# A change to a kernel

A Trainium2 kernel in raw Bass. Each change is traced through the code before it is run; then its result is given, and at the end why.

## The inputs

From the reference program:

~~~python
kernel_name = 'mk_perceiver_d2_seqx_r2_5acb4f'
~~~

The reference program's inputs, by name, type and shape:

~~~text
x: float32 [32, 32, 512]
ctx_1024: float32 [32, 257, 512]
L0_xattn_Wq: float32 [512, 512]
L0_xattn_bq: float32 [512]
L0_xattn_Wk: float32 [512, 512]
L0_xattn_bk: float32 [512]
L0_xattn_Wv: float32 [512, 512]
L0_xattn_bv: float32 [512]
L0_xattn_Wo: float32 [512, 512]
L0_xattn_bo: float32 [512]
L0_attn_Wq: float32 [512, 512]
L0_attn_Wk: float32 [512, 512]
L0_attn_Wv: float32 [512, 512]
L0_attn_gate_w: float32 [512, 512]
L0_attn_gate_b: float32 [512]
L0_attn_p_w: float32 [512, 512]
L0_attn_p_b: float32 [512]
L0_attn_out_w: float32 [512, 512]
L0_attn_out_b: float32 [512]
L0_attn_clock_w: float32 [512, 16]
L0_attn_clock_b: float32 [16]
L0_attn_ln1_g: float32 [512]
L0_attn_ln1_b: float32 [512]
L0_attn_ln2_g: float32 [512]
L0_attn_ln2_b: float32 [512]
L0_attn_mlp_w1: float32 [512, 2048]
L0_attn_mlp_b1: float32 [2048]
L0_attn_mlp_w2: float32 [2048, 512]
L0_attn_mlp_b2: float32 [512]
L0_ffn_Wg: float32 [512, 2048]
L0_ffn_bg: float32 [2048]
L0_ffn_Wu: float32 [512, 2048]
L0_ffn_bu: float32 [2048]
L0_ffn_Wd: float32 [2048, 512]
L0_ffn_bd: float32 [512]
L0_ffn_Wq: float32 [512, 512]
L0_ffn_keys: float32 [4, 64, 2, 64]
L0_ffn_down_embed: float32 [2048, 512]
L0_ffn_up_embed: float32 [2048, 512]
L1_xattn_ln_g: float32 [512]
L1_xattn_ln_b: float32 [512]
L1_xattn_Wq: float32 [512, 1024]
L1_xattn_Wkv: float32 [512, 2048]
L1_xattn_Wm: float32 [512, 1024]
L1_xattn_Wo: float32 [1024, 512]
L1_xattn_bo: float32 [512]
L1_attn_A: float32 [128]
L1_attn_Wb: float32 [512, 128]
L1_attn_bb: float32 [128]
L1_attn_Wc: float32 [128, 512]
L1_attn_bc: float32 [512]
L1_attn_Wd: float32 [512, 512]
L1_attn_bd: float32 [512]
L1_attn_Wdelta: float32 [512, 128]
L1_attn_bdelta: float32 [128]
L1_ffn_fast_b: float32 [16, 16]
L1_ffn_w_fc: float32 [2048, 512]
L1_ffn_w_proj: float32 [512, 2048]
L1_ffn_u: float32 [2048, 16]
L1_ffn_v: float32 [16, 512]
L1_ffn_gate: float32 []
~~~

## The kernel

This version passes the check below. Parts that the changes do not touch are left out, as marked.

~~~python
import numpy as np
import concourse.bass as bass
from concourse import mybir
from contextlib import ExitStack
B, L, D = 32, 32, 512
N = B * L
M = 257
KT_ = D // 128
TT = N // 128
C2 = N // 512
F = 2048
NQ = F // 512
TOPK = int(2 * np.log(L))
NKEYS, NEXP, PH = 64, 2048, 4
HD1, H1 = 64, 16
INNER = HD1 * H1
CT = 256
NCH, CB = N // CT, CT // L
OT1 = INNER // 128
EPS = 1e-5
# ... lines 21 to 61 left out
TABLE_AT, at = {}, 0
# ... lines 63 to 71 left out
COLUMN_AT, at = {}, 0
# ... lines 73 to 76 left out
def perceiver(nc, dram, out):
# ... lines 78 to 81 left out
    AX = mybir.AxisListType
    ctx = ExitStack()
    with ctx:
# ... lines 85 to 90 left out
        def tab(name, rows=128):
            a, n = TABLE_AT[name]
            return consts[0:rows, a:a + n]
        def col(name, i=0, rows=128):
            a = COLUMN_AT[name] + i
            return cols[0:rows, a:a + 1]
        XT = sb("XT", [128, 4, N])
        small = sb("small", [128, 64])
# ... lines 99 to 101 left out
        PIECES = 8
        with ExitStack() as until_last:
            def shared(name, shape):
                return until_last.enter_context(nc.sbuf_tensor(name, shape, f32))
# ... lines 106 to 109 left out
            RN = 17640
            R = shared("R", [128, RN])
        def over(n):
            until_last.enter_context(nc.sbuf_tensor(f"skip{len(skips)}", [128, n], f32))
            skips.append(n)
        skips = []
        with ExitStack() as until_last:
            def part(name, shape):
                return until_last.enter_context(nc.sbuf_tensor(name, shape, f32r))
# ... lines 119 to 125 left out
        with ExitStack() as until_last:
            def shared_r(name, shape):
                return until_last.enter_context(nc.sbuf_tensor(name, shape, f32r))
            over(2048)
            ctl = shared_r("ctl", [128, 4, 2, 256])
            over(4096 + 4096)
            wmh = shared_r("wmh", [128, 2, 4, 512])
            over(4 * 2048)
            wml = shared_r("wml", [128, 2, 4, 512])
            over(RN - 2048)
            cth = shared_r("cth", [128, 4, 2, 256])
# ... lines 137 to 139 left out
        def region(spec, base=R, limit=RN):
# ... lines 141 to 152 left out
        banks = [ctx.enter_context(nc.psum_tensor(f"bank{i}", [128, 512], f32)) for i in range(8)]
        act_bank_full, act_bank_free = sem("act_bank_full"), sem("act_bank_free")
        dve_bank_full, dve_bank_free = sem("dve_bank_full"), sem("dve_bank_free")
        slot_full = [sem(f"slot_full{i}") for i in range(6)]
# ... lines 157 to 166 left out
        ln_sq, ln_out, ln_gain = sem("ln_sq"), sem("ln_out"), sem("ln_gain")
        out_stored = sem("out_stored")
        S = {n: sem(n) for n in (
# ... lines 170 to 176 stand in the diff
            def __init__(self, banks):
                self.banks, self.at, self.n = banks, {}, 0
            def new(self, key):
# ... lines 180 to 183 left out
        UA, UV = Units(banks[0:4]), Units(banks[4:8])
        loads, slot_of, load_no, uses = [], {}, {}, [0] * 6
        turn = [0]
        def plan(name, src, slots=None):
            if slots is None:
                s = turn[0] % 6
                turn[0] += 1
            else:
                s = slots
            uses[s] += 1
            slot_of[name], load_no[name] = s, uses[s]
            loads.append((name, s, src))
        def rows4(w, r0=0, c0=0, nc_=512):
            return dram[w][r0:r0 + 512, c0:c0 + nc_].rearrange("(k p) n -> p k n", p=128)
        for n_, w in (("aq", "L0_xattn_Wq"), ("ak", "L0_xattn_Wk"), ("av", "L0_xattn_Wv"), ("ao", "L0_xattn_Wo"),
                      ("bv", "L0_attn_Wv"), ("bq", "L0_attn_Wq"), ("bk", "L0_attn_Wk"), ("bg", "L0_attn_gate_w"),
                      ("bp", "L0_attn_p_w"), ("bo", "L0_attn_out_w")):
# ... lines 201 to 224 left out
        for j in range(-1, NQ + 1):
            if j + 1 < NQ:
                plan(("ce", j + 1), rows4("downT", 0, 512 * j + 512), next(expert_slots))
            if j >= 1:
                plan(("cf", j - 1), rows4("L0_ffn_up_embed", 512 * j - 512), next(expert_slots))
# ... lines 230 to 241 stand in the diff
        plan("ed", rows4("L1_attn_Wd"))
        last_loads = [("ff", 0)] + [("fa", j) for j in range(NQ)] + [("fp", 0)]
        for j in range(1, NQ):
            last_loads += [("ff", j), ("fp", j)]
        raw_no = {name: i for i, name in enumerate(last_loads)}
        piece_used = {}
        released = {}
        def W(name):
            return arena[:, slot_of[name], :, :]
# ... lines 251 to 257 left out
        RL = region([("sq", (2, 2048)), ("r1", (2, 512)), ("r2", (2, 512))])
# ... lines 259 to 263 left out
                     ("t8", (PH, 8)), ("na", (2, PH, 8)), ("z", (1, 4)), ("rz", (1, 4)), ("ge", (PH, 8)), ("rs", (PH, 8)),
                     ("sd", (8, 64)), ("sel", (PH, 64))])
        RT = RC
# ... lines 267 to 282 stand in the diff
        RE = region([("dl", (1, N)), ("bb", (1, N)), ("z", (2, N)), ("t", (2, N)), ("reset", (1, N)), ("hh", (1, N)),
                     ("wc", (1, 512))])
        RE["sh"] = R[:, 13544:13544 + N].rearrange("p (b l) -> p b l", l=L)
        RF = region([("vT", (4, 16)), ("fb", (1, 16)), ("uT", (1, F)), ("z", (1, N)), ("z2", (1, N)),
                     ("half", (1, 512)), ("s", (1, 512)), ("sp", (1, 512)), ("ru", (1, 512)), ("diag", (1, 128)),
# ... lines 288 to 300 left out
        def normed(eng, l, c):
            if LNS[l]["g"]:
                eng.wait_ge(ln_gain, C2 * sum(1 for m in LNS[:l] if m["g"]) + c + 1)
            else:
                eng.wait_ge(ln_out, C2 * l + c + 1)
        def ch(c):
            return slice(512 * c, 512 * c + 512)
        def cs(cc):
            return slice(CT * cc, CT * cc + CT)
        def tl(t):
            return slice(128 * t, 128 * t + 128)
        block = ctx.enter_context(nc.Block())
        @block.tensor
        def _(pe):
            stage = [0]
            mm = nc.tensor.matmul
# ... lines 317 to 320 left out
            def open_act(key):
                u = UA.new(key)
                if u >= 4:
                    pe.wait_ge(act_bank_free, u - 3)
                return UA.banks[u % 4]
            def open_dve(key):
                u = UV.new(key)
                if u >= 4:
                    pe.wait_ge(dve_bank_free, u - 3)
                return UV.banks[u % 4]
            def on_act(key):
                pe.wait_ge(act_bank_free, UA.at[key] + 1)
            def on_dve(key):
                pe.wait_ge(dve_bank_free, UV.at[key] + 1)
            def weight(name):
                pe.wait_ge(slot_full[slot_of[name]], 16 * load_no[name])
            def free_after_act(name):
                released[name] = (act_bank_full, UA.n)
            def free_after_dve(name):
                released[name] = (dve_bank_full, UV.n)
            def linear(bank, w, cols_, x, xc, more=False):
                for k in range(4):
                    last = mm(bank, w[:, k, cols_], x[:, k, xc], start=(k == 0), stop=(k == 3 and not more))
                return last
            def layernorm(l):
                for c in range(C2):
                    b = open_dve(("mean", l, c))
                    linear(b[:, :], tab("mean_ones").unsqueeze(1).to_broadcast([128, 4, 128]), slice(0, 128), LNS[l]["src"], ch(c)
                           ).then_inc(dve_bank_full, 1)
                for c in range(C2):
                    pe.wait_ge(ln_sq, 2 * l + c + 1)
                    b = open_act(("var", l, c))
                    sq = RL["sq"][:, c].rearrange("p (k n) -> p k n", k=4)
                    linear(b[:, :], tab("mean_ones").unsqueeze(1).to_broadcast([128, 4, 128]), slice(0, 128), sq, slice(0, 512)
                           ).then_inc(act_bank_full, 1)
# ... lines 356 to 546 left out
            for j in range(-1, NQ + 1):
# ... lines 548 to 551 left out
                for t in range(TT):
# ... lines 553 to 555 left out
                    if 0 <= j < NQ:
# ... lines 557 to 560 left out
                        last.then_inc(dve_bank_full, 1)
                    if j >= 1:
                        if t == 0:
                            on_dve(("pt", j - 1, TT - 1))
                        b = open_dve(("cf", j - 1, t))
                        linear(b[:, :], W(("cf", j - 1)), tl(t % 4), SJ[(j - 1) % 3], ch(t // 4)).then_inc(dve_bank_full, 1)
                if j + 1 < NQ:
                    free_after_act(("ce", j + 1))
# ... lines 569 to 655 stand in the diff
                    b = open_dve(("dw", cc, o))
                    for k in range(8):
                        last = mm(b[:, 0:CT], W(("dw", cc, k // 4))[:, k % 4, tl(o)], Q1[:, k, :], start=(k == 0), stop=(k == 7))
# ... lines 659 to 664 stand in the diff
            layernorm(4)
            weight("edb")
            pe.wait_ge(in_small, 64)
            for c in range(C2):
                normed(pe, 4, c)
                b = open_act(("dl", c))
                linear(b[:, :], W("edb"), slice(0, 128), Y, ch(c)).then_inc(act_bank_full, 1)
            for c in range(C2):
                b = open_dve(("bb", c))
                linear(b[:, :], W("edb"), slice(128, 256), Y, ch(c)).then_inc(dve_bank_full, 1)
# ... lines 675 to 749 left out
            def step(ins):
                ins.then_inc(step_sem, 1)
                steps[0] += 1
                eng.wait_ge(step_sem, steps[0])
# ... lines 754 to 757 left out
        def _(act):
            end_stage, step = common(act, act_step)
            fn = nc.scalar.activation
            def unit(key):
                u = UA.at[key]
                act.wait_ge(act_bank_full, u + 1)
                return UA.banks[u % 4]
            def copy_out(dst, src):
                fn(dst, src, ACT.Copy).then_inc(act_bank_free, 1)
            def vrow(key):
                act.wait_ge(dve_bank_free, UV.at[key] + 1)
# ... lines 769 to 789 left out
            def split_high(n):
                if n < len(pieces):
                    name, o = pieces[n]
                    if n >= PIECES:
                        act.wait_ge(*piece_used[n - PIECES])
                    act.wait_ge(slot_full[slot_of[name]], 16 * load_no[name])
                    fn(piece_high[:, n % PIECES], W(name)[:, :, tl(o)], ACT.Copy).then_inc(S["w_high"], 1)
# ... lines 797 to 921 left out
            for j in range(NQ):
                if j == 0:
                    act.wait_ge(dve_bank_full, UV.at[("cd", 3, C2 - 1, 3)] + 1)
                if j >= 3:
                    act.wait_ge(dve_bank_full, UV.at[("cf", j - 3, TT - 1)] + 1)
                for t in range(TT):
# ... lines 928 to 981 stand in the diff
            step(fn(small[:, 33:34], small[:, 32:33], ACT.Exp, scale=-1.0))
            fn(small[:, 34:35], small[:, 33:34], ACT.Ln, bias=tab("one")).then_inc(S["e_a"], 1)
            for c in range(C2):
                b = unit(("dl", c))
                fn(RE["z"][:, 0, ch(c)], b[:, :], ACT.Identity, bias=col("L1_attn_bdelta")).then_inc(act_bank_free, 1)
            act.wait_ge(act_bank_free, UA.at[("dl", C2 - 1)] + 1)
# ... lines 988 to 1040 left out
        def _(dve):
            end_stage, step = common(dve, dve_step)
            v = nc.vector
            def unit(key):
                u = UV.at[key]
                dve.wait_ge(dve_bank_full, u + 1)
                return UV.banks[u % 4]
            def on_act(key):
                dve.wait_ge(act_bank_free, UA.at[key] + 1)
# ... lines 1050 to 1055 left out
                    v.tensor_tensor(spec["dst"][:, :, ch(c)], spec["src"][:, :, ch(c)],
                                    b[:, :].unsqueeze(1).to_broadcast([128, 4, 512]), ALU.subtract).then_inc(dve_bank_free, 1)
# ... lines 1058 to 1065 left out
                    v.tensor_tensor(x, x, RL["r2"][:, c, :].unsqueeze(1).to_broadcast([128, 4, 512]), ALU.mult
                                    ).then_inc(ln_out, 1)
# ... lines 1068 to 1074 left out
            def split_low(n):
                if n < len(pieces):
                    name, o = pieces[n]
                    dve.wait_ge(S["w_high"], n + 1)
                    v.tensor_tensor(piece_low[:, n % PIECES], W(name)[:, :, tl(o)], piece_high[:, n % PIECES].bitcast(f32),
                                    ALU.subtract).then_inc(S["w_low"], 1)
# ... lines 1081 to 1087 left out
            v.tensor_copy(ident_r[:, :], tab("ident"))
# ... lines 1089 to 1154 left out
                    v.tensor_tensor(RB["ot"][:, o, tl(t)], b[:, 0:128], RB["den"][:, 0, :], ALU.mult
                                    ).then_inc(dve_bank_free, 1)
# ... lines 1157 to 1334 left out
            def weigh(j, t):
# ... lines 1336 to 1338 left out
                v.tensor_tensor(x, b[:, :].rearrange("p (e n) -> p e n", e=4), x, ALU.mult).then_inc(dve_bank_free, 1)
            for n in range(TT * (NQ + 1) + 1):
                if n < TT * NQ:
                    spread(n // TT, n % TT)
                if 1 <= n <= TT * NQ:
                    weigh((n - 1) // TT, (n - 1) % TT)
                if n > TT:
# ... lines 1346 to 1389 stand in the diff
                    x = XT[:, o, cs(cc)]
                    v.scalar_tensor_tensor(x, unit(("dw", cc, o))[:, 0:CT], col("L1_xattn_bo", o), x, ALU.add, ALU.add
                                           ).then_inc(dve_bank_free, 1)
# ... lines 1393 to 1429 left out
            def ternary(name, dst, scale, done):
# ... lines 1431 to 1435 left out
                half = RF["half"][:, 0, :].unsqueeze(1).to_broadcast([128, 4, 512])
                step(v.tensor_scalar(RF["half"][:, 0, :], scale, 0.5, None, ALU.mult))
# ... lines 1438 to 1440 left out
            def scale_of(key, dst, cols_at):
# ... lines 1442 to 1444 left out
                for o in range(4):
                    step(v.tensor_tensor_reduce(out=RF["diag"][:, 0, :], in0=dst[:, tl(o)], in1=tab("ident"), scale=1.0,
                                                scalar=0.0, op0=ALU.mult, op1=ALU.add,
                                                accum_out=small[:, cols_at + o:cols_at + o + 1]))
# ... lines 1449 to 1487 left out
        def _(pool):
# ... lines 1489 to 1527 left out
            for n in range(TT * NQ):
# ... lines 1529 to 1535 left out
                for h in range(PH // 2, PH):
                    T = RC["Tx"][:, t, h, 8 * j:8 * j + 8].unsqueeze(2).to_broadcast([128, 8, 64])
                    Ry = RC["Ry"][:, t, h, :].unsqueeze(1).to_broadcast([128, 8, 64])
                    a = 512 * (h - PH // 2)
# ... lines 1540 to 1564 stand in the diff
                pool.wait_ge(S["f_hi"], n + 1)
                g.tensor_tensor(RF["r"][:, n % 2, :], RF["r"][:, n % 2, :], RF["r"][:, n % 2, :], ALU.mult).then_inc(S["f_q"], 1)
            end_stage()
        @block.sync
        def _(sp):
            slot_last = {}
            def load(i):
                name, s_, src = loads[i]
                if s_ in slot_last:
                    sem_, val = released[slot_last[s_]]
                    sp.wait_ge(sem_, val)
                dst = arena[:, s_, :, :]
                if src.shape[2] != 512:
                    dst = dst[:, :, 0:src.shape[2]]
                sp.dma_start(dst, src).then_inc(slot_full[s_], 16)
                slot_last[s_] = name
# ... lines 1581 to 1610 left out
            sp.wait_ge(S["x_low"], C2)
            sp.dma_start(CWQ, rows4("L0_ffn_Wq")).then_inc(S["c_wq"], 16)
            load(first_split)
            load(first_split + 1)
            sp.wait_ge(ln_out, 3 * C2)
            sp.dma_start(RC["kb"], dram["key_blocks"]).then_inc(S["c_kb"], 16)
            for i in range(first_split + 2, D_FIRST):
# ... lines 1618 to 1643 stand in the diff
            sp.dma_start(RE["wc"][:, 0, :], dram["L1_attn_Wc"]).then_inc(in_small, 16)
            def load_raw(i):
                kind, j = last_loads[i]
                if i >= 2:
                    before = last_loads[i - 2]
                    if before[0] == "fa":
                        sp.wait_ge(S["f_abs"], MAGS.index(before) + 1)
                    else:
                        sp.wait_ge(S["f_wf" if before[0] == "ff" else "f_wp"], before[1] + 1)
                src = rows4("w_fcT", 0, 512 * j) if kind == "ff" else rows4("w_projT", 512 * j)
# ... lines 1654 to 1669 left out
def layouts(inputs):
# ... lines 1671 to 1680 left out
    for name, n in COLUMNS:
        at_ = COLUMN_AT[name]
# ... lines 1683 to 1691 left out
    keys = a["L0_ffn_keys"]
    kb = np.zeros((128, 4, 128), np.float32)
    for part in range(2):
# ... lines 1695 to 1706 left out
def kernel(**inputs):
# ... lines 1708 to 1712 left out
    dram = {k: nc.dram_tensor(f"in_{k}", v.shape, f32, kind="ExternalInput").ap() for k, v in arrays.items()}
    dram["scratch"] = nc.dram_tensor("scratch", (32, 2048), f32).ap()
# ... lines 1715 to 1718 left out
~~~

## The check

Each version is built for the chip and then run in the instruction-level simulator with its race detector on. The run must end, and the outputs must be finite and agree with the reference within bounds. A version can fail by a data race, a semaphore race, a deadlock, NaN or inf, wrong values, a read of memory that it has not written, or a refusal by the build. The simulator fills memory that was never written with NaN and refuses most reads of bytes that still belong to an earlier tile.

## Change 1, to the kernel above

~~~diff
--- before.py
+++ after.py
@@ -170,7 +170,7 @@
             "b_ckln", "b_clock", "b_gsp", "b_gcs", "b_gcp", "b_pdif", "b_pexp", "b_sq", "b_qk", "b_cos",
             "c_topin", "c_topexp", "c_p", "c_kb", "c_fac", "c_dense", "c_ee", "c_mul", "c_y", "c_wq",
             "w_high", "w_low", "x_high", "x_low", "h_high", "h_low",
-            "d_self", "d_qbd", "d_max", "d_ct", "d_chi", "d_clo", "d_whi", "d_wlo", "d_ct256", "d_probn",
+            "d_self", "d_zero", "d_max", "d_ct", "d_chi", "d_clo", "d_whi", "d_wlo", "d_ct256",
             "e_a", "e_sp", "e_cum", "e_exp", "e_hh", "f_abs", "f_wp", "f_wf", "f_yhi",
             "f_ylo", "f_used", "f_hi", "f_q", "f_lo")}
         class Units:
@@ -230,12 +230,17 @@
         D_FIRST = len(loads)
         for h in range(2):
             plan(("dm", h), rows4("L1_xattn_Wm", 0, 512 * h), 4 + h)
-        for cc in range(NCH):
-            for w, src, off in (("dq", "L1_xattn_Wq", 0), ("dk", "L1_xattn_Wkv", 0), ("dv", "L1_xattn_Wkv", INNER)):
-                for h in range(2):
-                    plan((w, cc, h), rows4(src, 0, off + 512 * h), h)
+        PROJ = {"dq": ("L1_xattn_Wq", 0), "dk": ("L1_xattn_Wkv", 0), "dv": ("L1_xattn_Wkv", INNER)}
+        def plan_d(w, cc):
             for h in range(2):
-                plan(("dw", cc, h), rows4("L1_xattn_Wo", 512 * h), h)
+                src = rows4("L1_xattn_Wo", 512 * h) if w == "dw" else rows4(PROJ[w][0], 0, PROJ[w][1] + 512 * h)
+                plan((w, cc, h), src, h)
+        for w in ("dq", "dk", "dv"):
+            plan_d(w, 0)
+        for cc in range(1, NCH):
+            for w, of in (("dk", cc), ("dv", cc), ("dw", cc - 1), ("dq", cc)):
+                plan_d(w, of)
+        plan_d("dw", NCH - 1)
         E_FIRST = len(loads)
         turn[0] = 0
         plan("edb", dram["L1_delta_b"].rearrange("(k p) n -> p k n", p=128))
@@ -267,16 +272,23 @@
         CWQ = XN[:, 2:4].rearrange("p a b -> p (a b)").rearrange("p (k n) -> p k n", k=4)
         hid_raw = R[:, 16384:16384 + 1024].rearrange("p (i n) -> p i n", i=2)
         SJ = [H[:, 0], H[:, 1], XN]
-        RD = region([("kt", (8, 2, 322)), ("vt", (2, 3, 1024)), ("ct", (4, 514)), ("m256", (8, 32)), ("c256", (4, 32)), ("qbd", (2, 512))],
-                    limit=RN - 2048)
-        RDa = region([("p", (8, 289)), ("pt", (4, 384))],
+        RD = region([("kt", (8, 2, 322)), ("tail", (8, 128)), ("vt", (4, 1024)), ("vtail", (1, 1024)), ("ct", (4, 512)),
+                     ("pt", (4, 512))], limit=RN - 2048)
+        RDa = region([("p", (4, 612)), ("ptail", (1, 512)), ("aot", (2, 256)), ("m256", (8, 32)), ("c256", (4, 32))],
                      base=arena[:, 2:4, :, :].rearrange("p s a b -> p (s a b)"), limit=4096)
+        LND = dict(sq=RD["vt"].rearrange("p a b -> p (a b)").rearrange("p (c n) -> p c n", c=2), r2=RD["pt"])
         gate_buf, p_buf = [H[:, 1, 0, :], H[:, 1, 3, :]], [H[:, 1, 1, :], RB["p2"][:, 0, :]]
         EE = RC["sim"].rearrange("p t n -> p (t n)").rearrange("p (i n) -> p i n", i=2)
         TR = RC["s"].rearrange("p i n -> p (i n)").rearrange("p (i n) -> p i n", i=2)
         kt = RD["kt"]
-        qbd = [RD["qbd"][:, i].rearrange("p (o c) -> p o c", o=8) for i in range(2)]
-        ct = RD["ct"].rearrange("p k (b m) -> p k b m", b=2)[:, :, :, 0:256]
+        ct = RD["ct"].rearrange("p k (b m) -> p k b m", b=2)
+        keys = kt.rearrange("p o i m -> p o (i m)")
+        def batch_keys(bb):
+            return keys[:, :, 289 * (bb % 2):289 * (bb % 2) + 289]
+        def probs(bb, g, a, n):
+            at_ = 320 * (bb % 2) + (a + 33 if bb % 2 else a)
+            return RDa["p"][:, g, at_:at_ + n]
+        tail = RD["tail"].rearrange("p o (i m) -> p o i m", i=2)
         Q1 = Y[:, 0:2].rearrange("p a b -> p (a b)").rearrange("p (o t) -> p o t", o=8)
         K1 = H[:, 0, 0:2].rearrange("p a b -> p (a b)").rearrange("p (o t) -> p o t", o=8)
         V1 = H[:, 0, 2:4].rearrange("p a b -> p (a b)").rearrange("p (o t) -> p o t", o=8)
@@ -569,87 +581,141 @@
                 if j >= 1:
                     free_after_dve(("cf", j - 1))
             end_stage()
-            layernorm(3)
-            def pv_group(b, bb, g):
-                on_dve(("ptr", bb, g))
-                if g == 0:
-                    on_act(("vt", bb, 2, 1))
-                    on_dve(("vt", bb, 2, 0))
-                for x in range(2):
-                    o = 2 * g + x
-                    for blk, n in ((0, 128), (1, 128), (2, 33)):
-                        last = mm(b[:, 64 * o:64 * o + 64], RD["vt"][0:n, bb % 2, blk, tl(o)],
-                                  RDa["pt"][0:n, g, 128 * blk + 64 * x:128 * blk + 64 * x + 64],
-                                  start=(blk == 0), stop=(blk == 2))
-                return last
+            def memory(pr, units):
+                pe.wait_ge(S["d_clo"], pr + 1)
+                for o in units:
+                    b = open_dve(("mem", pr, o)) if o < 2 else open_act(("mem", pr, o))
+                    for k in range(4):
+                        wh, wl = wmh[:, o // 4, k, tl(o % 4)], wml[:, o // 4, k, tl(o % 4)]
+                        for n_, (w_, c_) in enumerate(((wh, cth), (wh, ctl), (wl, cth))):
+                            last = mm(b[:, :].rearrange("p (a c) -> p a c", a=2), w_, c_[:, k, :, :],
+                                      start=(k == 0 and n_ == 0), stop=(k == 3 and n_ == 2))
+                    last.then_inc(dve_bank_full if o < 2 else act_bank_full, 1)
+            def projections(cc, names):
+                for w in names:
+                    for o in range(OT1):
+                        weight((w, cc, o // 4))
+                        b = open_act((w, cc, o))
+                        linear(b[:, 0:CT], W((w, cc, o // 4)), tl(o % 4), XN, cs(cc)).then_inc(act_bank_full, 1)
+                        free_after_act((w, cc, o // 4))
+            def value_blocks(bb, blk, half, on_act_):
+                b, full = (open_act(("vt", bb, blk, half)), act_bank_full) if on_act_ else (open_dve(("vt", bb, blk, half)), dve_bank_full)
+                for o in range(4):
+                    last = nc.tensor.transpose(b[:, tl(o)], kt[:, 4 * half + o, bb % 2, 128 * blk:128 * blk + 128], tab("ident"))
+                last.then_inc(full, 1)
+            def attention_scores(bb):
+                tk = slice(32 * (bb % CB), 32 * (bb % CB) + 32)
+                for half in range(2):
+                    two = [open_act(("sc", bb, 2 * half + par)) for par in range(2)]
+                    for c in range(4):
+                        for par in range(2):
+                            rows = slice(64 * par, 64 * par + 64)
+                            last = mm(two[par][32 * c:32 * c + 32, 0:289], Q1[rows, 4 * half + c, tk],
+                                      batch_keys(bb)[rows, 4 * half + c, :], start=True, stop=True, tile_position=(64 * par, 32 * c))
+                            if c == 3:
+                                last.then_inc(act_bank_full, 1)
+            def out_rows(pr):
+                on_dve(("pv", 2 * pr + 1))
+                b = open_act(("ot", pr))
+                for i in range(2):
+                    for half in range(2):
+                        last = nc.tensor.transpose(b[:, tl(2 * i + half)], RDa["aot"][:, i, tl(half)], tab("ident"))
+                last.then_inc(act_bank_full, 1)
+            def prob_blocks(bb):
+                on_act(("sc", bb, 3))
+                for blk in range(2):
+                    b = open_dve(("prT", bb, blk))
+                    for g in range(4):
+                        last = nc.tensor.transpose(b[:, tl(g)], probs(bb, g, 128 * blk, 128), tab("ident"))
+                    last.then_inc(dve_bank_full, 1)
+            def prob_tail(pr):
+                b = open_dve(("ptail", pr))
+                for g in range(4):
+                    last = nc.tensor.transpose(b[:, tl(g)], RDa["p"][:, g, 256:384], tab("ident"))
+                last.then_inc(dve_bank_full, 1)
+            def weighted(bb):
+                i = bb % 2
+                on_dve(("ptail", bb // 2))
+                on_act(("vt", bb - i, 1, 0))
+                b = open_dve(("pv", bb))
+                def part(lhs, rhs, first, row, stop):
+                    for g in range(4):
+                        for c in range(4):
+                            a = 128 * (4 * (g // 2) + c) + 64 * (g % 2)
+                            last = mm(b[32 * c:32 * c + 32, 64 * g:64 * g + 64], lhs[:, 128 * g + 32 * c:128 * g + 32 * c + 32],
+                                      rhs[:, a:a + 64], start=(first and g == 0), stop=stop, tile_position=(row, 32 * c),
+                                      skip_group_check=True)
+                    return last
+                part(RD["pt"][:, 2 * i], RD["vt"][:, 2 * i], True, 0, False)
+                part(RD["pt"][:, 2 * i + 1], RD["vt"][:, 2 * i + 1], False, 0, False)
+                part(RDa["ptail"][64 * i:64 * i + 33, 0], RD["vtail"][64 * i:64 * i + 33, 0], False, 64 * i, True
+                     ).then_inc(dve_bank_full, 1)
+            for c in range(C2):
+                b = open_dve(("mean", 3, c))
+                linear(b[:, :], tab("mean_ones").unsqueeze(1).to_broadcast([128, 4, 128]), slice(0, 128), XT, ch(c)
+                       ).then_inc(dve_bank_full, 1)
+            pe.wait_ge(S["d_wlo"], 2)
+            memory(0, range(0, 4))
+            for c in range(C2):
+                pe.wait_ge(ln_sq, 2 * 3 + c + 1)
+                b = open_act(("var", 3, c))
+                linear(b[:, :], tab("mean_ones").unsqueeze(1).to_broadcast([128, 4, 128]), slice(0, 128),
+                       LND["sq"][:, c].rearrange("p (k n) -> p k n", k=4), slice(0, 512)).then_inc(act_bank_full, 1)
+            memory(0, range(4, 8))
             pe.wait_ge(S["d_ct256"], 16)
             weight(("dm", 0))
             weight(("dm", 1))
             b = open_act("m256")
             for o in range(OT1):
                 for k in range(4):
-                    last = mm(b[:, 32 * o:32 * o + 32], W(("dm", o // 4))[:, k, tl(o % 4)], RD["c256"][:, k, :],
+                    last = mm(b[:, 32 * o:32 * o + 32], W(("dm", o // 4))[:, k, tl(o % 4)], RDa["c256"][:, k, :],
                               start=(k == 0), stop=(k == 3))
             last.then_inc(act_bank_full, 1)
-            def memory(pr):
-                pe.wait_ge(S["d_clo"], pr + 1)
-                for o in range(OT1):
-                    b = open_act(("mem", pr, o))
-                    for k in range(4):
-                        wh, wl = wmh[:, o // 4, k, tl(o % 4)], wml[:, o // 4, k, tl(o % 4)]
-                        for n_, (w_, c_) in enumerate(((wh, cth), (wh, ctl), (wl, cth))):
-                            last = mm(b[:, :].rearrange("p (a c) -> p a c", a=2), w_, c_[:, k, :, :],
-                                      start=(k == 0 and n_ == 0), stop=(k == 3 and n_ == 2))
-                    last.then_inc(act_bank_full, 1)
+            normed(pe, 3, 0)
+            projections(0, ("dq", "dk", "dv"))
             for cc in range(NCH):
-                normed(pe, 3, cc * CT // 512)
-                for w in ("dq", "dk", "dv"):
-                    for o in range(OT1):
-                        weight((w, cc, o // 4))
-                        b = open_act((w, cc, o))
-                        linear(b[:, 0:CT], W((w, cc, o // 4)), tl(o % 4), XN, cs(cc)).then_inc(act_bank_full, 1)
-                        free_after_act((w, cc, o // 4))
-                if cc == 0:
-                    pe.wait_ge(S["d_wlo"], 2)
-                    memory(0)
                 for pr in range(CB // 2 * cc, CB // 2 * (cc + 1)):
+                    b0, b1 = 2 * pr, 2 * pr + 1
+                    on_dve(("mem", pr, 1))
                     on_act(("mem", pr, OT1 - 1))
-                    for i in range(2):
-                        bb = 2 * pr + i
-                        pe.wait_ge(S["d_self"], bb + 1)
-                        for blk, (a, n) in enumerate(((0, 128), (128, 128), (289, 33))):
-                            for half, (open_, full) in enumerate(((open_dve, dve_bank_full), (open_act, act_bank_full))):
-                                b = open_(("vt", bb, blk, half))
-                                for o in range(4):
-                                    last = nc.tensor.transpose(b[0:n, tl(o)], kt[:, 4 * half + o, i, a:a + n], tab("ident"))
-                                last.then_inc(full, 1)
-                        pe.wait_ge(S["d_qbd"], bb + 1)
-                        for g in range(4):
-                            b = open_act(("sc", bb, g))
-                            for x in range(2):
-                                last = mm(b[64 * x:64 * x + 64, 0:289], qbd[bb % 2][:, 2 * g + x, :],
-                                          kt[:, 2 * g + x, i, 0:289], start=True, stop=True, tile_position=(0, 64 * x))
-                            last.then_inc(act_bank_full, 1)
-                    if pr + 1 < B // 2:
-                        memory(pr + 1)
-                    steps_ = [(2 * pr + i, g) for i in range(2) for g in range(4)]
-                    for n_ in range(10):
-                        if n_ < 8:
-                            bb, g = steps_[n_]
-                            pe.wait_ge(S["d_probn"], 4 * bb + g + 1)
-                            pr_t = RDa["p"][:, 4 * (bb % 2) + g, :]
-                            b = open_dve(("ptr", bb, g))
-                            nc.tensor.transpose(b[:, 0:128], pr_t[:, 0:128], tab("ident"))
-                            nc.tensor.transpose(b[:, 128:256], pr_t[:, 128:256], tab("ident"))
-                            nc.tensor.transpose(b[0:33, 256:384], pr_t[:, 256:289], tab("ident")).then_inc(dve_bank_full, 1)
-                        if n_ >= 2:
-                            bb, g = steps_[n_ - 2]
-                            if g == 0:
-                                bo_ = open_act(("pvd", bb))
-                            last = pv_group(bo_, bb, g)
-                            if g == 3:
-                                last.then_inc(act_bank_full, 1)
-                on_act(("pvd", CB * cc + CB - 1))
+                    for blk in range(2):
+                        for half in range(2):
+                            value_blocks(b0, blk, half, half == 0)
+                    on_act((("dv", cc, OT1 - 1)))
+                    pe.wait_ge(S["d_self"], pr + 1)
+                    attention_scores(b0)
+                    for blk in range(2):
+                        for half in range(2):
+                            value_blocks(b1, blk, half, False)
+                    for half in range(2):
+                        b = open_dve(("vtail", pr, half))
+                        for o in range(4):
+                            last = nc.tensor.transpose(b[:, tl(o)], RD["tail"][:, 4 * half + o, :], tab("ident"))
+                        last.then_inc(dve_bank_full, 1)
+                    attention_scores(b1)
+                    if pr % (CB // 2):
+                        out_rows(pr - 1)
+                    more = pr + 1 < B // 2
+                    if more:
+                        memory(pr + 1, range(0, 3))
+                    prob_blocks(b0)
+                    if more:
+                        memory(pr + 1, range(3, 4))
+                    prob_blocks(b1)
+                    if more:
+                        memory(pr + 1, range(4, 5))
+                    prob_tail(pr)
+                    if more:
+                        memory(pr + 1, range(5, 6))
+                    weighted(b0)
+                    if more:
+                        memory(pr + 1, range(6, 8))
+                    weighted(b1)
+                if cc + 1 < NCH:
+                    normed(pe, 3, (cc + 1) * CT // 512)
+                    projections(cc + 1, ("dk", "dv"))
+                out_rows(CB // 2 * (cc + 1) - 1)
+                on_act(("ot", CB // 2 * (cc + 1) - 1))
                 for h in range(2):
                     weight(("dw", cc, h))
                 for o in range(4):
@@ -659,6 +725,8 @@
                     last.then_inc(dve_bank_full, 1)
                 for h in range(2):
                     free_after_dve(("dw", cc, h))
+                if cc + 1 < NCH:
+                    projections(cc + 1, ("dq",))
             for h in range(2):
                 released[("dm", h)] = (stage_done, 4 * (stage[0] + 1))
             end_stage()
@@ -928,54 +996,79 @@
                     b = unit(("ce", j, t))
                     fn(SJ[j % 3][:, t % 4, ch(t // 4)], b[:, :], ACT.Silu).then_inc(act_bank_free, 1)
             end_stage()
-            layernorm(3)
-            b = unit("m256")
-            copy_out(RD["m256"], b[:, 0:256].rearrange("p (o b) -> p o b", o=8))
             def split_high(pr):
-                act.wait_ge(S["d_ct"], 16 * (pr + 1))
+                act.wait_ge(S["d_ct"], 32 * (pr + 1))
                 if pr:
                     act.wait_ge(act_bank_full, UA.at[("mem", pr - 1, OT1 - 1)] + 1)
                 fn(cth[:, :, :, :], ct, ACT.Copy).then_inc(S["d_chi"], 1)
-            def memory(pr):
-                if pr:
-                    act.wait_ge(act_bank_full, UA.at[("sc", 2 * pr - 1, 3)] + 1)
-                for o in range(OT1):
-                    b = unit(("mem", pr, o))
-                    copy_out(kt[:, o, :, 0:256], b[:, :].rearrange("p (i m) -> p i m", i=2))
-                if pr + 1 < B // 2:
-                    split_high(pr + 1)
+            def memory(pr, units):
+                for o in units:
+                    copy_out(kt[:, o, :, 0:256], unit(("mem", pr, o))[:, :].rearrange("p (i m) -> p i m", i=2))
+            def projections(cc, names):
+                for w, dst in names:
+                    for o in range(OT1):
+                        copy_out(dst[:, o, :], unit((w, cc, o))[:, 0:CT])
+            def exponentials(bb):
+                for g in range(4):
+                    x = 4 * (bb % 2) + g
+                    b = unit(("sc", bb, g))
+                    act.wait_ge(S["d_max"], 2 * bb + g // 2 + 1)
+                    if bb >= 2:
+                        act.wait_ge(dve_bank_full, UV.at[("ptail", bb // 2 - 1)] + 1)
+                    else:
+                        act.wait_ge(S["d_zero"], 2)
+                    fn(RDa["p"][:, g, 320 * (bb % 2):320 * (bb % 2) + 289], b[:, 0:289], ACT.Exp, bias=small[:, 16 + x:17 + x], scale=HD1 ** -0.5,
+                       accum_out=small[:, 24 + x:25 + x]).then_inc(act_bank_free, 1)
+            def out_rows(pr):
+                b = unit(("ot", pr))
+                at_ = 64 * (pr % (CB // 2))
+                copy_out(Q1[:, :, at_:at_ + 64].rearrange("p o (i q) -> p i o q", i=2),
+                         b[:, :].rearrange("p (i o q) -> p i o q", i=2, o=8))
             for h in range(2):
+                act.wait_ge(slot_full[slot_of[("dm", h)]], 16 * load_no[("dm", h)])
                 fn(wmh[:, h], W(("dm", h)), ACT.Copy).then_inc(S["d_whi"], 1)
             split_high(0)
+            for c in range(C2):
+                vrow(("mean", 3, c))
+                fn(LND["sq"][:, c].rearrange("p (k n) -> p k n", k=4), XN[:, :, ch(c)], ACT.Square).then_inc(ln_sq, 1)
+            memory(0, range(2, 4))
+            for c in range(C2):
+                b = unit(("var", 3, c))
+                fn(LND["r2"][:, c, :], b[:, :], ACT.Sqrt, bias=tab("eps2"), scale=1.0 + EPS).then_inc(act_bank_free, 1)
+            memory(0, range(4, 8))
+            split_high(1)
+            copy_out(RDa["m256"], unit("m256")[:, 0:256].rearrange("p (o b) -> p o b", o=8))
+            for c in range(C2):
+                act.wait_ge(ln_out, 2 * 3 + c + 1)
+                for k in range(4):
+                    x = XN[:, k, ch(c)]
+                    last = fn(x, x, ACT.Identity, scale=col("L1_xattn_ln_g", k), bias=col("L1_xattn_ln_b", k))
+                last.then_inc(ln_gain, 1)
+            projections(0, (("dq", Q1), ("dk", K1), ("dv", V1)))
             for cc in range(NCH):
-                for w, dst in (("dq", Q1), ("dk", K1), ("dv", V1)):
-                    for o in range(OT1):
-                        copy_out(dst[:, o, :], unit((w, cc, o))[:, 0:CT])
-                if cc == 0:
-                    memory(0)
                 for pr in range(CB // 2 * cc, CB // 2 * (cc + 1)):
-                    for bb in (2 * pr, 2 * pr + 1):
-                        if bb >= 2:
-                            act.wait_ge(act_bank_full, UA.at[("pvd", bb - 2)] + 1)
-                        for blk, n in ((0, 128), (1, 128), (2, 33)):
-                            copy_out(RD["vt"][0:n, bb % 2, blk, 512:1024], unit(("vt", bb, blk, 1))[0:n, :])
-                        for g in range(4):
-                            x = 4 * (bb % 2) + g
-                            b = unit(("sc", bb, g))
-                            act.wait_ge(S["d_max"], 4 * bb + g + 1)
-                            if bb >= 2:
-                                act.wait_ge(dve_bank_full, UV.at[("ptr", bb - 2, g)] + 1)
-                            fn(RDa["p"][:, x, :], b[:, 0:289], ACT.Exp, bias=small[:, 16 + x:17 + x], scale=HD1 ** -0.5,
-                               accum_out=small[:, 24 + x:25 + x]).then_inc(act_bank_free, 1)
+                    b0, b1 = 2 * pr, 2 * pr + 1
+                    if pr:
+                        act.wait_ge(dve_bank_full, UV.at[("pv", b1 - 2)] + 1)
+                    else:
+                        act.wait_ge(ln_out, 4 * C2)
+                    for blk in range(2):
+                        copy_out(RD["vt"][:, blk, 0:512], unit(("vt", b0, blk, 0))[:, :])
+                    exponentials(b0)
+                    exponentials(b1)
+                    if pr % (CB // 2):
+                        out_rows(pr - 1)
                     if pr + 1 < B // 2:
-                        memory(pr + 1)
-                    for bb in (2 * pr, 2 * pr + 1):
-                        b = unit(("pvd", bb))[:, :].rearrange("p (o c) -> p o c", o=8)
-                        tk = slice(32 * (bb % CB), 32 * (bb % CB) + 32)
-                        fn(Q1[0:64, :, tk], b[0:64, :, 0:32], ACT.Copy)
-                        copy_out(Q1[64:128, :, tk], b[64:128, :, 32:64])
+                        memory(pr + 1, range(2, 8))
+                        if pr + 2 < B // 2:
+                            split_high(pr + 2)
+                if cc + 1 < NCH:
+                    act.wait_ge(S["d_self"], CB // 2 * (cc + 1))
+                    projections(cc + 1, (("dk", K1), ("dv", V1)))
+                out_rows(CB // 2 * (cc + 1) - 1)
                 if cc + 1 < NCH:
                     act.wait_ge(dve_bank_full, UV.at[("dw", cc, 3)] + 1)
+                    projections(cc + 1, (("dq", Q1),))
             end_stage()
             layernorm(4)
             step(fn(small[:, 32:33], col("L1_attn_A"), ACT.Abs))
@@ -1346,44 +1439,72 @@
                     t = (n - 1) % TT
                     add_to_stream(("cf", (n - 1) // TT - 1, t), t % 4, t // 4)
             end_stage()
-            layernorm(3)
-            dve.wait_ge(act_bank_full, UA.at["m256"] + 1)
-            for h in range(2):
-                dve.wait_ge(S["d_whi"], h + 1)
-                w = W(("dm", h))
-                v.tensor_tensor(wml[:, h], w, wmh[:, h].bitcast(f32), ALU.subtract).then_inc(S["d_wlo"], 1)
             def split_low(pr):
                 dve.wait_ge(S["d_chi"], pr + 1)
                 v.tensor_tensor(ctl[:, :, :, :], ct, cth[:, :, :, :].bitcast(f32), ALU.subtract).then_inc(S["d_clo"], 1)
+            def centre(c):
+                b = unit(("mean", 3, c))
+                v.tensor_tensor(XN[:, :, ch(c)], XT[:, :, ch(c)], b[:, :].unsqueeze(1).to_broadcast([128, 4, 512]), ALU.subtract
+                                ).then_inc(dve_bank_free, 1)
+            def values(bb, halves):
+                for blk in range(2):
+                    for half in halves:
+                        b = unit(("vt", bb, blk, half))
+                        v.tensor_copy(RD["vt"][:, 2 * (bb % 2) + blk, 512 * half:512 * half + 512], b[:, :]).then_inc(dve_bank_free, 1)
+            def maxima(bb):
+                for half in range(2):
+                    x = 16 + 4 * (bb % 2) + 2 * half
+                    for par in range(2):
+                        u = UA.at[("sc", bb, 2 * half + par)]
+                        dve.wait_ge(act_bank_full, u + 1)
+                        last = v.reduce_max(small[:, x + par:x + par + 1], UA.banks[u % 4][:, 0:289], AX.X)
+                    step(last)
+                    v.tensor_scalar(small[:, x:x + 2], small[:, x:x + 2], -HD1 ** -0.5, None, ALU.mult).then_inc(S["d_max"], 1)
+            def memory(pr):
+                for o in range(2):
+                    b = unit(("mem", pr, o))
+                    v.tensor_copy(kt[:, o, :, 0:256], b[:, :].rearrange("p (i m) -> p i m", i=2)).then_inc(dve_bank_free, 1)
+            def weighted(bb):
+                b, i = unit(("pv", bb)), bb % 2
+                v.tensor_tensor(RDa["aot"][:, i, :].rearrange("p (g d) -> p g d", g=4),
+                                b[:, 0:256].rearrange("p (g d) -> p g d", g=4),
+                                small[:, 24 + 4 * i:28 + 4 * i].unsqueeze(2).to_broadcast([128, 4, 64]), ALU.mult
+                                ).then_inc(dve_bank_free, 1)
+            for h in range(2):
+                dve.wait_ge(S["d_whi"], h + 1)
+                v.tensor_tensor(wml[:, h], W(("dm", h)), wmh[:, h].bitcast(f32), ALU.subtract).then_inc(S["d_wlo"], 1)
+            centre(0)
             split_low(0)
+            centre(1)
+            memory(0)
+            for c in range(C2):
+                on_act(("var", 3, c))
+                step(v.reciprocal(LND["r2"][:, c, :], LND["r2"][:, c, :]))
+                x = XN[:, :, ch(c)]
+                v.tensor_tensor(x, x, LND["r2"][:, c, :].unsqueeze(1).to_broadcast([128, 4, 512]), ALU.mult).then_inc(ln_out, 1)
             split_low(1)
             for cc in range(NCH):
                 for pr in range(CB // 2 * cc, CB // 2 * (cc + 1)):
-                    for bb in (2 * pr, 2 * pr + 1):
-                        if bb >= 2:
-                            dve.wait_ge(act_bank_full, UA.at[("pvd", bb - 2)] + 1)
-                        for blk, n in ((0, 128), (1, 128), (2, 33)):
-                            b = unit(("vt", bb, blk, 0))
-                            v.tensor_copy(RD["vt"][0:n, bb % 2, blk, 0:512], b[0:n, :]).then_inc(dve_bank_free, 1)
-                        for g_ in range(4):
-                            x = 16 + 4 * (bb % 2) + g_
-                            u = UA.at[("sc", bb, g_)]
-                            dve.wait_ge(act_bank_full, u + 1)
-                            step(v.reduce_max(small[:, x:x + 1], UA.banks[u % 4][:, 0:289], AX.X))
-                            v.tensor_scalar(small[:, x:x + 1], small[:, x:x + 1], -HD1 ** -0.5, None, ALU.mult
-                                            ).then_inc(S["d_max"], 1)
-                    for bb in (2 * pr, 2 * pr + 1):
-                        for g_ in range(4):
-                            x = 4 * (bb % 2) + g_
-                            on_act(("sc", bb, g_))
-                            step(v.reciprocal(small[:, 24 + x:25 + x], small[:, 24 + x:25 + x]))
-                            v.tensor_scalar(RDa["p"][:, x, :], RDa["p"][:, x, :], small[:, 24 + x:25 + x], None, ALU.mult
-                                            ).then_inc(S["d_probn"], 1)
-                    for bb in (2 * pr, 2 * pr + 1):
-                        for g_ in range(4):
-                            b = unit(("ptr", bb, g_))
-                            v.tensor_copy(RDa["pt"][:, g_, 0:256], b[:, 0:256])
-                            v.tensor_copy(RDa["pt"][0:33, g_, 256:384], b[0:33, 256:384]).then_inc(dve_bank_free, 1)
+                    b0, b1 = 2 * pr, 2 * pr + 1
+                    values(b0, (1,))
+                    maxima(b0)
+                    values(b1, (0, 1))
+                    maxima(b1)
+                    for half in range(2):
+                        v.tensor_copy(RD["vtail"][:, 0, 512 * half:512 * half + 512], unit(("vtail", pr, half))[:, :]
+                                      ).then_inc(dve_bank_free, 1)
+                    if pr + 1 < B // 2:
+                        memory(pr + 1)
+                    for bb in (b0, b1):
+                        for blk in range(2):
+                            v.tensor_copy(RD["pt"][:, 2 * (bb % 2) + blk, :], unit(("prT", bb, blk))[:, :]).then_inc(dve_bank_free, 1)
+                    v.tensor_copy(RDa["ptail"][:, 0, :], unit(("ptail", pr))[:, :]).then_inc(dve_bank_free, 1)
+                    on_act(("sc", b1, 3))
+                    if pr % (CB // 2):
+                        dve.wait_ge(act_bank_full, UA.at[("ot", pr - 1)] + 1)
+                    step(v.reciprocal(small[:, 24:32], small[:, 24:32]))
+                    weighted(b0)
+                    weighted(b1)
                     if pr + 2 < B // 2:
                         split_low(pr + 2)
                 for o in range(4):
@@ -1540,25 +1661,23 @@
                     last = g.tensor_tensor(TR[:, n % 2, a:a + 512].rearrange("p (x y) -> p x y", x=8), T, Ry, ALU.subtract)
                 last.then_inc(S["c_ee"], 1)
             end_stage()
-            step(g.memset(RD["qbd"], 0.0))
-            for bb in range(B):
-                pr, i, cc, lb = bb // 2, bb % 2, bb // CB, bb % CB
-                if lb == 0:
-                    pool.wait_ge(act_bank_free, UA.at[("dv", cc, OT1 - 1)] + 1)
-                if i == 0 and pr:
+            g.memset(RD["tail"], 0.0).then_inc(S["d_zero"], 1)
+            g.memset(RDa["p"], 0.0).then_inc(S["d_zero"], 1)
+            pool.wait_ge(S["d_zero"], 2)
+            pool.wait_ge(act_bank_free, UA.at["m256"] + 1)
+            for pr in range(B // 2):
+                cc = pr // (CB // 2)
+                pool.wait_ge(act_bank_free, UA.at[("dv", cc, OT1 - 1)] + 1)
+                if pr:
                     pool.wait_ge(act_bank_full, UA.at[("sc", 2 * pr - 1, 3)] + 1)
-                if bb:
-                    pool.wait_ge(S["d_qbd"], bb)
-                tk = slice(32 * lb, 32 * lb + 32)
-                for at_ in (256, 289):
-                    g.tensor_copy(kt[:, :, i, at_:at_ + 1], RD["m256"][:, :, bb:bb + 1])
-                g.tensor_copy(kt[:, :, i, 257:289], K1[:, :, tk])
-                g.tensor_copy(kt[:, :, i, 290:322], V1[:, :, tk]).then_inc(S["d_self"], 1)
-                if bb >= 2:
-                    pool.wait_ge(act_bank_full, UA.at[("sc", bb - 2, 3)] + 1)
-                pool.wait_ge(S["d_self"], bb + 1)
-                step(g.tensor_copy(qbd[i][0:64, :, 0:32], Q1[0:64, :, tk]))
-                g.tensor_copy(qbd[i][64:128, :, 32:64], Q1[64:128, :, tk]).then_inc(S["d_qbd"], 1)
+                at_ = 64 * (pr % (CB // 2))
+                last_key = RDa["m256"][:, :, 2 * pr:2 * pr + 2].unsqueeze(3)
+                own = keys[:, :, 256:322].rearrange("p o (i m) -> p o i m", i=2)
+                g.tensor_copy(own[:, :, :, 0:1], last_key)
+                g.tensor_copy(tail[:, :, :, 0:1], last_key)
+                g.tensor_copy(own[:, :, :, 1:33], K1[:, :, at_:at_ + 64].rearrange("p o (i t) -> p o i t", i=2))
+                g.tensor_copy(tail[:, :, :, 1:33], V1[:, :, at_:at_ + 64].rearrange("p o (i t) -> p o i t", i=2)
+                              ).then_inc(S["d_self"], 1)
             end_stage()
             end_stage()
             for n in range(8 * NQ):
@@ -1618,26 +1737,33 @@
                 if loads[i][0] == ("ce", 2):
                     slot_last.update({s_: "pieces" for s_ in range(2, 6)})
                 load(i)
-            per = (E_FIRST - D_FIRST - 2) // NCH
             def load_ct(pr):
                 if pr:
                     sp.wait_ge(S["d_clo"], pr)
-                sp.dma_start(RD["ct"], dram["ctxT"].rearrange("(k p) n -> p k n", p=128)[:, :, 514 * pr:514 * pr + 514]
-                             ).then_inc(S["d_ct"], 16)
+                two = dram["ctxT"].rearrange("(k p) (b m) -> p k b m", p=128, m=M)
+                for i in range(2):
+                    sp.dma_start(ct[:, :, i, :], two[:, :, 2 * pr + i, 0:256]).then_inc(S["d_ct"], 16)
             load(D_FIRST)
             load(D_FIRST + 1)
             sp.wait_ge(stage_done, 4 * 4)
-            sp.dma_start(RD["c256"], dram["ctx_lastT"].rearrange("(k p) b -> p k b", p=128)).then_inc(S["d_ct256"], 16)
-            load(D_FIRST + 2)
-            load(D_FIRST + 3)
             load_ct(0)
+            sp.dma_start(RDa["c256"], dram["ctx_lastT"].rearrange("(k p) b -> p k b", p=128)).then_inc(S["d_ct256"], 16)
+            for i in range(2, 4):
+                load(D_FIRST + i)
             load_ct(1)
+            for i in range(4, 8):
+                load(D_FIRST + i)
+            at_ = D_FIRST + 8
             for cc in range(NCH):
-                lo = D_FIRST + 2 + per * cc
-                for i in range(lo + (2 if cc == 0 else 0), lo + per):
-                    load(i)
+                ahead = 2 if cc + 1 < NCH else 0
+                for i in range(ahead):
+                    load(at_ + i)
                 for pr in range(CB // 2 * cc + 2, min(CB // 2 * (cc + 1) + 2, B // 2)):
                     load_ct(pr)
+                many = 8 if cc + 1 < NCH else 2
+                for i in range(ahead, many):
+                    load(at_ + i)
+                at_ += many
             load(E_FIRST)
             load(E_FIRST + 1)
             sp.wait_ge(ln_out, 5 * C2)
~~~

### Trace

1. The diff, in order.
 - Semaphores: `d_qbd` and `d_probn` go, `d_zero` comes.
 - Plan: slots 0/1 now load in the order dq, dk, dv for chunk 0, then dk, dv, dw(cc-1), dq per chunk.
 - Regions: RD gets `kt`, `tail`, `vt`, `vtail`, `ct`, `pt`. RDa (arena slots 2-3) gets `p`, `ptail`, `aot`, `m256`, `c256`. LND aliases `vt` and `pt`.
 - PE: layernorm 3 is opened up, `memory` runs ahead of "m256", attention uses 32-column tiles.
 - ACT: waits for dm itself, splits, does the layernorm parts, then exponentials and `out_rows`.
 - DVE: the wait on "m256" goes; centre, memory, maxima and weighted come.
 - Pool: zeroes `tail` and `p`, fills the own keys.
 - SP: `load_ct` makes two DMAs per pair; load order follows the plan.

2. Space. RD: 5152 + 1024 + 4096 + 1024 + 2048 + 2048 = 15392 words against 17640 - 2048 = 15592, so 800 bytes spare per partition. RDa: 2448 + 512 + 512 + 256 + 128 = 3856 against 4096, so 960 bytes spare. Both fit.

3. SP order. After dm, SP loads D_FIRST+2..3 (dq), then +4..7 (dk, dv), so `at_ = D_FIRST + 8` is the first of chunk 1. Chunks 0-2 take 2 + 6 loads (dk; dv, dw, dq); chunk 3 takes 2 (dw). That matches `plan_d`. Could `load_ct` block dv? For cc=0 it issues pairs 2..5; pair 5 waits `d_clo` >= 5, which is `split_low(4)` at the end of DVE pair 2. PE needs dv of chunk 1 only after pair 3. No cycle.

4. `d_ct`. Two DMAs add 16 each and ACT waits `32 * (pr + 1)`: 32, 64, ..., 512. `load_ct(1)` waits `d_clo` 1, which follows ACT's wait for 32, so pairs never overlap on the count. The Trainium skill's DMA page says only the full count means all data landed; here the full sum of both is waited for.

5. `cth`/`ctl` reuse. `split_high(pr)` waits for "mem", pr-1, unit 7. PE writes units in order, and the skill's TensorE page states that matmuls complete in program order, so units 0 and 1 on the DVE banks have finished as well. `split_low` follows `d_chi`. Closed.

6. Key packing. A flattened `kt` row has 644 columns: batch 0 at 0:256, own keys 256:289 and 289:322, batch 1 memory 322:578. `batch_keys(1)` is 289:578. Its probabilities sit at 320..608, own part 320..352, memory from 353, as `probs` has it. The tail transpose takes 256:384, so batch 0's own lands on rows 0..32 and batch 1's on rows 64..96, matching `vtail` from `tail` (64 per batch). Gap columns 289..319 come from the memset under `d_zero`. Consistent.

7. `vt`/`pt` as LND. ACT's first vt copy waits `ln_out` >= 8, the last layernorm 3 product. DVE writes its `vt` parts after its own waits for "var", and its `pt` parts after PE transposes that waited for ACT's exponentials, which stand behind that same `ln_out` wait. For pair 1, ACT waits "pv" of batch 1, so both old blocks are consumed. Closed.

8. PV accumulation. `start=(first and g == 0)` clears one bank × quadrant per c; g=1..3 find the bits clear and overwrite, then later blocks add. The PSUM page allows this with disjoint columns. The row-64 tail tile follows full-height matmuls into that bank; overlapping row groups leave only a small doubt there.

9. The dropped wait on DVE. Before: `dve.wait_ge(act_bank_full, UA.at["m256"] + 1)` stood ahead of `v.tensor_tensor(wml[:, h], w, wmh...)`. What did it protect? "m256" reads `W(("dm", o // 4))`, arena slots 4 and 5. Where is `wml`? The overlay stack runs `over(2048)`, `ctl` 2048, `over(4096 + 4096)`, `wmh` 4096, `over(4 * 2048)`, `wml` 4096, `over(RN - 2048)`, `cth` 2048. In words: ctl 2048..4096, wmh 12288..16384, wml 24576..28672, cth 28672 + 15592 onwards.

10. Is that the arena? The allocations of Y, XN, H, arena are left out, but the skips fit one layout: Y (4096), XN (4096), H (8192) fill 0..16384, six slots of 2048 fill 16384..28672, R starts at 28672. `cth` then takes the last 2048 of R, exactly the `limit=RN - 2048` kept free by RD. `ctl` takes Y's second half, beside Q1 in `Y[:, 0:2]`; `wmh` takes H[:, 1], beside K1 and V1 in H[:, 0]. `over(4 * 2048)` skips slots 0-3, so `wml` is slots 4 and 5, the very bytes of dm. The old wait has just this meaning.

11. New order. DVE waits only `d_whi`, then writes `wml[:, h] = W(dm) - wmh` in place, incrementing `d_wlo`. PE does `pe.wait_ge(S["d_wlo"], 2)`, `memory(0, ...)`, and only afterwards opens "m256" with
`mm(b[:, 32 * o:32 * o + 32], W(("dm", o // 4))[:, k, tl(o % 4)], RDa["c256"][:, k, :], ...)`.
`weight(("dm", h))` only re-tests the load count, long met; nothing reloads slots 4/5 in between. So every schedule reads the low residue instead of Wm. The accesses are ordered through `d_wlo`, so this is no race, and the bytes are finite and written, so neither NaN nor a stale-tile refusal is expected.

12. Size of the error. `m256` is the projected 257th context row, key and value both, for all 32 batches. It becomes almost zero (only the rounding residue of the weights). ACT copies it to `RDa["m256"]`, Pool copies it into `own[..., 0:1]` and `tail[..., 0:1]`. One of 289 keys then has score near 0 and value near 0 in every head and batch. With near-even weights, 1/289 of the value mass is lost from the attention output, which is added to the residual stream. The high/low splitting around it points to a tight bound.

13. Weighing. Waits, loads and spaces traced elsewhere hold; the row-tile doubt of step 8 is only possible. The overwritten weights are met on every schedule and give finite wrong numbers. The layout rests on arithmetic over unseen allocations, yet four overlays agree with it. The forecast is wrong values.

Verdict before the run: it gives wrong values (chance of passing: 6 in 100).

### Result

The version read memory that it had not written, or went out of bounds.

~~~text
RuntimeError: Attempt to read data for sbuf tensor arena (id: 15) accessed memory that's potentially conflicting with
  - wml (line 128, 
~~~

## Trying a fix

Steps 9 to 11 found this fault, though forecast as wrong values: the refused `arena` read is the "m256" matmul on slots 4 and 5, which `wml` now owns. The message is cut after `wml`. The repair must place that read before the `wml` writes.

~~~diff
--- before.py
+++ after.py
@@ -655,12 +655,4 @@
                 linear(b[:, :], tab("mean_ones").unsqueeze(1).to_broadcast([128, 4, 128]), slice(0, 128), XT, ch(c)
                        ).then_inc(dve_bank_full, 1)
-            pe.wait_ge(S["d_wlo"], 2)
-            memory(0, range(0, 4))
-            for c in range(C2):
-                pe.wait_ge(ln_sq, 2 * 3 + c + 1)
-                b = open_act(("var", 3, c))
-                linear(b[:, :], tab("mean_ones").unsqueeze(1).to_broadcast([128, 4, 128]), slice(0, 128),
-                       LND["sq"][:, c].rearrange("p (k n) -> p k n", k=4), slice(0, 512)).then_inc(act_bank_full, 1)
-            memory(0, range(4, 8))
             pe.wait_ge(S["d_ct256"], 16)
             weight(("dm", 0))
@@ -672,4 +664,12 @@
                               start=(k == 0), stop=(k == 3))
             last.then_inc(act_bank_full, 1)
+            pe.wait_ge(S["d_wlo"], 2)
+            memory(0, range(0, 4))
+            for c in range(C2):
+                pe.wait_ge(ln_sq, 2 * 3 + c + 1)
+                b = open_act(("var", 3, c))
+                linear(b[:, :], tab("mean_ones").unsqueeze(1).to_broadcast([128, 4, 128]), slice(0, 128),
+                       LND["sq"][:, c].rearrange("p (k n) -> p k n", k=4), slice(0, 512)).then_inc(act_bank_full, 1)
+            memory(0, range(4, 8))
             normed(pe, 3, 0)
             projections(0, ("dq", "dk", "dv"))
@@ -1032,4 +1032,5 @@
                 vrow(("mean", 3, c))
                 fn(LND["sq"][:, c].rearrange("p (k n) -> p k n", k=4), XN[:, :, ch(c)], ACT.Square).then_inc(ln_sq, 1)
+            copy_out(RDa["m256"], unit("m256")[:, 0:256].rearrange("p (o b) -> p o b", o=8))
             memory(0, range(2, 4))
             for c in range(C2):
@@ -1038,5 +1039,4 @@
             memory(0, range(4, 8))
             split_high(1)
-            copy_out(RDa["m256"], unit("m256")[:, 0:256].rearrange("p (o b) -> p o b", o=8))
             for c in range(C2):
                 act.wait_ge(ln_out, 2 * 3 + c + 1)
@@ -1471,4 +1471,5 @@
                                 small[:, 24 + 4 * i:28 + 4 * i].unsqueeze(2).to_broadcast([128, 4, 64]), ALU.mult
                                 ).then_inc(dve_bank_free, 1)
+            dve.wait_ge(act_bank_full, UA.at["m256"] + 1)
             for h in range(2):
                 dve.wait_ge(S["d_whi"], h + 1)
~~~

The matmuls now finish before DVE overwrites `dm`, and PE needs no `d_wlo` to reach them, so the restored wait closes no cycle. ACT frees "m256" before memory units 2 and 3, matching PE's new unit order. Pool's wait meets a smaller count, but its "dv" wait is later anyway. Space totals stay. The remaining risk is a hidden fault in the attention part, such as the mixed row tiles of step 8; passing is more likely than not. Chance of passing: 77 in 100.

The patched version passed the check.

The pass bears out that the "m256" read behind the `wml` writes was the refused one, an identification the message alone did not give. The patch cures the fault; it gives up `memory(0, ...)` ahead of "m256". DVE's restored wait also holds `centre(0)`, which does not need it, until those matmuls end. The PE move, the ACT move and the wait were only run together, and the patched version was not run on a chip.

## Why change 1 failed

The check's text says that the simulator refuses most reads of bytes that still belong to an earlier tile. The message shows this for two overlaid tensors: `arena` was read where `wml` had been written, and the order through `d_wlo` did not excuse the read.

Before the change, "m256" stood ahead of `memory(0)` on PE, and DVE waited for `act_bank_full` to count it before writing `wml`. Restoring that wait alone would deadlock: PE would wait for `d_wlo` before "m256", and DVE for "m256" before `d_wlo`.

A chip would be harmed, though that was not run: by the code's order the matmul would multiply the low residue instead of Wm, giving a wrong `m256`.

The trace in hindsight. Step 11 reached the right lines, then closed with "neither NaN nor a stale-tile refusal is expected". It assumed that written, finite, semaphore-ordered bytes may be read under either name. `wml` and `arena` are separate tensors, so the read of `W(("dm", ...))` had to be tested against the check's rule on ownership. The refusal stops the run before the wrong values of step 12 can appear; those remain the likely result on a chip, not run.

Steps 9 and 10, which place `wml` on slots 4 and 5, hold: the lines that allocate `arena` are left out, but the message names `wml` as the tensor in conflict with it. Step 8 left a doubt about the tail's row tile at 64. The patched version keeps those lines, and its simulator pass does not settle that point for a chip.

To carry over. When a change reorders work over overlaid tensors, list for each overlay write every later read under the other tensor's name. In this checker such a read, even ordered and finite, was refused before any wrong value could be compared.
